# Layer 1 weight scaling and the edge-window validity test moved from the vector engine to GpSimd

A Trainium2 kernel in raw Bass, reviewed for correctness before it was run.

## The reference

~~~python
import numpy as np
import jax
import jax.numpy as jnp
def _softmax(x, axis=-1):
    return jax.nn.softmax(x, axis=axis)
def _gelu(x):
    return jax.nn.gelu(x, approximate=True)
def _silu(x):
    return jax.nn.silu(x)
def _sigmoid(x):
    return jax.nn.sigmoid(x)
def _layernorm(x, axis=-1, eps=1e-05):
    m = jnp.mean(x, axis=axis, keepdims=True)
    v = jnp.var(x, axis=axis, keepdims=True)
    return (x - m) / jnp.sqrt(v + eps)
def _scatter_add(tgt, idx, src, axis=0):
    return tgt.at[idx].add(src)
def _segment_sum(src, seg, n):
    return jax.ops.segment_sum(src, seg, n)
kernel_name = 'mk_gnn_resnorm_d1_gnn_r16_6e1e0a'
def setup_inputs(seed: int=0):
    np.random.seed(seed)
    _w = jnp.asarray
    def _rec_inputs():
        import jax
        import jax.numpy as jnp
        _gk = jax.random.key(seed)
        x = -0.0008691 + 1 * jax.random.normal(jax.random.fold_in(_gk, 1), (3125, 128), jnp.float32)
        _s = jax.random.randint(jax.random.fold_in(_gk, 2), (50000,), 0, 3125, jnp.int32)
        _d = jax.random.randint(jax.random.fold_in(_gk, 3), (50000,), 0, 3125, jnp.int32)
        _loop = jnp.arange(3125, dtype=jnp.int32)
        src = jnp.concatenate([_s, _d, _loop])
        dst = jnp.concatenate([_d, _s, _loop])
        _o = jnp.argsort(dst, stable=True)
        src = src[_o]
        dst = dst[_o]
        return (x, src, dst)
    x, src, dst = _rec_inputs()
    def _L0_gnn_setup():
        import jax, jax.numpy as jnp
        import numpy as np
        N = 625
        E = 10000
        IN = 128
        H1, C1 = (4, 128)
        H2, C2 = (2, 128)
        def transformer_conv(x, src, dst, Wq, bq, Wk, bk, Wv, bv, Ws, bs, H, C, concat):
            n = x.shape[0]
            q = (x @ Wq + bq).reshape(n, H, C)
            k = (x @ Wk + bk).reshape(n, H, C)
            v = (x @ Wv + bv).reshape(n, H, C)
            alpha = jnp.einsum('ehc,ehc->eh', q[dst], k[src]) / jnp.sqrt(jnp.float32(C))
            amax = jax.ops.segment_max(alpha, dst, num_segments=n)
            amax = jax.lax.stop_gradient(jnp.where(jnp.isfinite(amax), amax, 0.0))
            p = jnp.exp(alpha - amax[dst])
            denom = jax.ops.segment_sum(p, dst, num_segments=n) + 1e-16
            out = jax.ops.segment_sum(p[:, :, None] * v[src], dst, num_segments=n)
            out = out / denom[:, :, None]
            out = out.reshape(n, H * C) if concat else out.mean(axis=1)
            return out + x @ Ws + bs
        key = jax.random.key(seed)
        ks = jax.random.split(key, 20)
        w = lambda k, s: jax.random.normal(k, s, jnp.float32) * 0.02
        inp = {'x': jax.random.normal(ks[0], (N, IN), jnp.float32), 'edge_index': jax.random.randint(ks[1], (2, E), 0, N, jnp.int32), 'Wq1': w(ks[2], (IN, H1 * C1)), 'bq1': w(ks[3], (H1 * C1,)), 'Wk1': w(ks[4], (IN, H1 * C1)), 'bk1': w(ks[5], (H1 * C1,)), 'Wv1': w(ks[6], (IN, H1 * C1)), 'bv1': w(ks[7], (H1 * C1,)), 'Ws1': w(ks[8], (IN, H1 * C1)), 'bs1': w(ks[9], (H1 * C1,)), 'Wq2': w(ks[10], (H1 * C1, H2 * C2)), 'bq2': w(ks[11], (H2 * C2,)), 'Wk2': w(ks[12], (H1 * C1, H2 * C2)), 'bk2': w(ks[13], (H2 * C2,)), 'Wv2': w(ks[14], (H1 * C1, H2 * C2)), 'bv2': w(ks[15], (H2 * C2,)), 'Ws2': w(ks[16], (H1 * C1, C2)), 'bs2': w(ks[17], (C2,))}
        return inp
    _L0_gnn_all = _L0_gnn_setup()
    _L0_gnn_in = {k: v for k, v in _L0_gnn_all.items() if k in ('Wq1', 'bq1', 'Wk1', 'bk1', 'Wv1', 'bv1', 'Ws1', 'bs1', 'Wq2', 'bq2', 'Wk2', 'bk2', 'Wv2', 'bv2', 'Ws2', 'bs2')}
    del _L0_gnn_all
    return {'x': x, 'src': src, 'dst': dst, 'L0_gnn_Wq1': _L0_gnn_in['Wq1'], 'L0_gnn_bq1': _L0_gnn_in['bq1'], 'L0_gnn_Wk1': _L0_gnn_in['Wk1'], 'L0_gnn_bk1': _L0_gnn_in['bk1'], 'L0_gnn_Wv1': _L0_gnn_in['Wv1'], 'L0_gnn_bv1': _L0_gnn_in['bv1'], 'L0_gnn_Ws1': _L0_gnn_in['Ws1'], 'L0_gnn_bs1': _L0_gnn_in['bs1'], 'L0_gnn_Wq2': _L0_gnn_in['Wq2'], 'L0_gnn_bq2': _L0_gnn_in['bq2'], 'L0_gnn_Wk2': _L0_gnn_in['Wk2'], 'L0_gnn_bk2': _L0_gnn_in['bk2'], 'L0_gnn_Wv2': _L0_gnn_in['Wv2'], 'L0_gnn_bv2': _L0_gnn_in['bv2'], 'L0_gnn_Ws2': _L0_gnn_in['Ws2'], 'L0_gnn_bs2': _L0_gnn_in['bs2']}
def reference(x, src, dst, L0_gnn_Wq1, L0_gnn_bq1, L0_gnn_Wk1, L0_gnn_bk1, L0_gnn_Wv1, L0_gnn_bv1, L0_gnn_Ws1, L0_gnn_bs1, L0_gnn_Wq2, L0_gnn_bq2, L0_gnn_Wk2, L0_gnn_bk2, L0_gnn_Wv2, L0_gnn_bv2, L0_gnn_Ws2, L0_gnn_bs2):
    import jax
    import jax.numpy as jnp
    def _L0_gnn_ref(x, edge_index, Wq1, bq1, Wk1, bk1, Wv1, bv1, Ws1, bs1, Wq2, bq2, Wk2, bk2, Wv2, bv2, Ws2, bs2):
        import jax, jax.numpy as jnp
        import numpy as np
        N = 625
        E = 10000
        IN = 128
        H1, C1 = (4, 128)
        H2, C2 = (2, 128)
        def transformer_conv(x, src, dst, Wq, bq, Wk, bk, Wv, bv, Ws, bs, H, C, concat):
            n = x.shape[0]
            q = (x @ Wq + bq).reshape(n, H, C)
            k = (x @ Wk + bk).reshape(n, H, C)
            v = (x @ Wv + bv).reshape(n, H, C)
            alpha = jnp.einsum('ehc,ehc->eh', q[dst], k[src]) / jnp.sqrt(jnp.float32(C))
            amax = jax.ops.segment_max(alpha, dst, num_segments=n)
            amax = jax.lax.stop_gradient(jnp.where(jnp.isfinite(amax), amax, 0.0))
            p = jnp.exp(alpha - amax[dst])
            denom = jax.ops.segment_sum(p, dst, num_segments=n) + 1e-16
            out = jax.ops.segment_sum(p[:, :, None] * v[src], dst, num_segments=n)
            out = out / denom[:, :, None]
            out = out.reshape(n, H * C) if concat else out.mean(axis=1)
            return out + x @ Ws + bs
        src, dst = (edge_index[0], edge_index[1])
        h = transformer_conv(x, src, dst, Wq1, bq1, Wk1, bk1, Wv1, bv1, Ws1, bs1, H1, C1, True)
        h = jax.nn.relu(h)
        out = transformer_conv(h, src, dst, Wq2, bq2, Wk2, bk2, Wv2, bv2, Ws2, bs2, H2, C2, False)
        return out
    edge_index = jnp.stack([src, dst])
    x = _layernorm(x + _L0_gnn_ref(x, edge_index, L0_gnn_Wq1, L0_gnn_bq1, L0_gnn_Wk1, L0_gnn_bk1, L0_gnn_Wv1, L0_gnn_bv1, L0_gnn_Ws1, L0_gnn_bs1, L0_gnn_Wq2, L0_gnn_bq2, L0_gnn_Wk2, L0_gnn_bk2, L0_gnn_Wv2, L0_gnn_bv2, L0_gnn_Ws2, L0_gnn_bs2), axis=-1)
    return x
_drawn_inputs = setup_inputs
def setup_inputs(seed=0):
    import zlib
    import numpy as np
    out = dict(_drawn_inputs(seed))
    spreads = {}
    factors = {'L0_gnn_Wq1': 8.0,
     'L0_gnn_bq1': 8.0,
     'L0_gnn_Wk1': 8.0,
     'L0_gnn_bk1': 64.0,
     'L0_gnn_Wv1': 4.489,
     'L0_gnn_bv1': 7.583,
     'L0_gnn_bs1': 8.0,
     'L0_gnn_Wq2': 8.0,
     'L0_gnn_bq2': 40.597,
     'L0_gnn_Wk2': 8.0,
     'L0_gnn_bk2': 64.0,
     'L0_gnn_bv2': 4.539,
     'L0_gnn_bs2': 2.871}
    for name, (base, spread) in spreads.items():
        noise = np.random.default_rng([zlib.crc32(name.encode()), seed]).standard_normal(out[name].shape)
        drawn = base * np.exp(spread * noise) if base else spread * noise
        out[name] = jnp.asarray(drawn.astype(out[name].dtype))
    for name, factor in factors.items():
        out[name] = (out[name] * factor).astype(out[name].dtype)
    return out
~~~

## The kernel before

This version passed the check below.

Parts that the change does not touch are left out, as marked.

~~~python
import math
from contextlib import ExitStack
import concourse.bass as bass
import concourse.mybir as mybir
F32 = mybir.dt.float32
F16 = mybir.dt.float16
BF16 = mybir.dt.bfloat16
I32 = mybir.dt.int32
ALU = mybir.AluOpType
ACT = mybir.ActivationFunctionType
AX = mybir.AxisListType
N = 3125
TP = 125
NT = N // TP
C = 128
H1, H2 = 4, 2
E = 103125
CE = 125
NCH = E // CE
CG = 11
CP = NCH // CG
PT = 4
PW = PT * TP
PIECES = [(a, min(a + PW, N)) for a in range(0, N, PW)]
NP = len(PIECES)
JW = 4 * C
JPIECES = [(a, min(a + JW, N)) for a in range(0, N, JW)]
FB = 16
CUTS = ((0, 512), (512, 1024), (1024, 1536), (1536, 2048), (2048, 2432), (2432, 2816), (2816, N))
HALVES = ((0, 1), (2, 3))
ND = 4
NQ = len(CUTS) - ND
EXP_PARTS = ((0, 1), (2, 3), (4, 5, 6))
LEAD = 5
NORM_GROUPS = ((0, 12), (12, 23), (23, NT))
STORES_AT = {(14, 0): ((0, 6),), (14, 1): ((6, 12),), (24, 1): ((12, 18),), (NT, 0): ((18, 23), (23, NT))}
NORMS_AT = {(13, h, k): (6 * h + k - 1,) for h in range(2) for k in range(1, 7)}
NORMS_AT.update({(24, h, k): tuple(range(12 + 6 * h + k - 1, min(23, 12 + 6 * h + k))) for h in range(2) for k in range(1, 7)})
ROW_SPLIT = ((0, 112), (112, TP))
WD = 6
CB = 150
CA = -(-N // CB)
ROWS = WD * CA
WB = 6
KW = 2
PAIR = 2
BIG = 1.5 * 2.0 ** 23
NBAT = -(-N // (WD * WB))
WG = 5
NWP = WG * C
SLOTS = KW * C
PER_BANK = 512 // CB
BANKS_PER = WB // PER_BANK
PAIRS = 2
LARGEST_AFTER, LISTS_AFTER, BOUNDS_AT, SCALE_AFTER, ROOT_AT, KV_FROM, CHECK_AFTER = 1, 5, 4, 7, 8, 15, 17
LISTS_AT = (9, 10, 12, 13)
HOTS = 3
LOGS = 4
UNIT_BANKS = 3
SOON = 4
LOG_SPLIT = ((0, 112), (112, ROWS))
SLOW = 3
MID = 1600.0
FAR = 300.0
STEEP = 2.0 ** 100
NO_COUNT = 2.0 ** -60
SCALE = float(C) ** -0.5
TINY = 1e-30
NO_EDGE = 1e28
P_UP = 2.0 ** 14
LOG_P_UP = math.log(P_UP)
V_UP = 2.0 ** 12
EXPONENT = 0x7F800000
INVERSE = 254 << 23
EPS_DENOM = 1e-16
EPS_NORM = 1e-5
def wait(eng, sem, value):
    if not (isinstance(value, int) and value <= 0):
        eng.wait_ge(sem, value)
def blocks_in(cut):
    return range(cut[0] // C, -(-cut[1] // C))
def width_of(b):
    return min(C, N - b * C)
def build(nc, x, src, dst, Wq1, bq1, Wk1, bk1, Wv1, bv1, Ws1, bs1,
          Wq2, bq2, Wk2, bk2, Wv2, bv2, Ws2, bs2, out):
    mask_dram = nc.dram_tensor("mask_scratch", (NBAT * WB * WD, CA * CB), F32, kind="Internal").ap()
    hT_dram = nc.dram_tensor("hT_scratch", (C, H1, N), F32, kind="Internal").ap()
    with ExitStack() as ctx:
        def sb(name, shape, dt=F32):
            return ctx.enter_context(nc.sbuf_tensor(name, shape, dt))
        ident = sb("ident", [C, C])
        s_seen = ctx.enter_context(nc.semaphore("wait_seen"))
        h_max = sb("h_max", [C, H1, NT, 1])
        with ExitStack() as lay:
            def sb1(name, shape, dt=F32):
                return lay.enter_context(nc.sbuf_tensor(name, shape, dt))
# ... lines 97 to 111 left out
        with ExitStack() as lay:
            def sb2(name, shape, dt=F32):
                return lay.enter_context(nc.sbuf_tensor(name, shape, dt))
# ... lines 115 to 127 left out
class Scales:
    def __init__(self, nc, sb, sem, layer, H, KC, W, v_row, bias_cols, v_back, abs_w, up, bank, ident):
        self.nc, self.H, self.KC, self.W = nc, H, KC, W
        self.v_row, self.cols = v_row, bias_cols
        self.v_back, self.abs_w, self.bank, self.ident = v_back, abs_w, bank, ident
        self.top = sb(f"feature_max{layer}", [C, KC])
        self.top_b = sb(f"feature_max_b{layer}", [C, KC, C])
        self.abs_rows = sb(f"bias_rows{layer}", [C, 3, H * C])
        self.up = up
        names = ("abs_weights", "feature_bounds", "bounds_summed", "ratio", "root", "scales", "scale_columns", "scaled")
        (self.s_abs, self.s_top, self.s_bound, self.s_ratio, self.s_root, self.s_up, self.s_colp, self.s_scaled) = (
            sem(f"{n}_ready{layer}") for n in names)
    def magnitudes(self, act):
        for i in range(3):
            act.activation(self.abs_w[:, i, :, :], self.W[i][:, :, :], ACT.Abs).then_inc(self.s_abs, 1)
            act.activation(self.abs_rows[:, i, :], self.v_row[:, :] if i == 2 else self.abs_rows[:, i, :], ACT.Abs).then_inc(self.s_abs, 1)
    def root(self, act):
        act.wait_ge(self.s_ratio, 1)
        act.activation(self.up[:, 0, :], self.up[:, 0, :], ACT.Sqrt).then_inc(self.s_root, 1)
    def bounds(self, pe):
        pe.wait_ge(self.s_abs, 6)
        pe.wait_ge(self.s_top, 1)
        for i in range(3):
            for k in range(self.KC):
                last = pe.matmul(self.bank[i][:, 0:self.H * C], self.top_b[:, k, :], self.abs_w[:, i, k, :],
                                 start=k == 0, stop=k == self.KC - 1)
            last.then_inc(self.s_bound, 1)
    def columns(self, pe):
        pe.wait_ge(self.s_up, 1)
        for i in range(2):
            for h in range(self.H):
                n = i * self.H + h
                last = pe.matmul(self.bank[4][:, n:n + 1], self.up[0:1, i, h * C:(h + 1) * C], self.ident[0:1, 0:1],
                                 start=True, stop=True)
        last.then_inc(self.s_colp, 1)
    def largest(self, dve, link, features):
        link(dve.tensor_reduce(self.top[:, :], features, AX.XY, ALU.max, apply_absolute_value=True))
        dve.tensor_copy(self.top_b[:, :, :], self.top[:, :].unsqueeze(2).broadcast_to([C, self.KC, C])
                        ).then_inc(self.s_top, 1)
    def power(self, dve, link, to, of):
        link(dve.tensor_scalar(to.bitcast(I32), of.bitcast(I32), EXPONENT, None, ALU.bitwise_and))
    def inverse(self, dve, link, to, of, sem=None):
        link(dve.tensor_scalar(to.bitcast(I32), of.bitcast(I32), -1, INVERSE, ALU.mult, ALU.add), sem)
    def scale(self, dve, link):
        self.scale_bounds(dve, link)
        self.scale_weights(dve, link)
        self.scale_columns(dve, link)
    def scale_bounds(self, dve, link):
        up, bound, H = self.up, self.abs_rows, self.H
        for i in range(3):
            dve.wait_ge(self.s_bound, i + 1)
            ins = dve.scalar_tensor_tensor(bound[:, i, :], self.bank[i][:, 0:H * C], TINY, bound[:, i, :], ALU.max, ALU.add)
        link(ins)
        self.power(dve, link, up[:, 0, :], bound[:, 0, :])
        self.inverse(dve, link, up[:, 0, :], up[:, 0, :])
        dve.tensor_tensor(up[:, 0, :], bound[:, 1, :], up[:, 0, :], ALU.mult).then_inc(self.s_ratio, 1)
        self.power(dve, link, self.v_back[:, :], bound[:, 2, :])
        self.inverse(dve, link, up[:, 2, :], self.v_back[:, :])
        dve.tensor_scalar(self.v_back[:, :], self.v_back[:, :], 1.0 / (V_UP * P_UP), None, ALU.mult)
        link(dve.tensor_scalar(up[:, 2, :], up[:, 2, :], V_UP, None, ALU.mult))
    def scale_weights(self, dve, link):
        up, H = self.up, self.H
        dve.wait_ge(self.s_root, 1)
        self.power(dve, link, up[:, 0, :], up[:, 0, :])
        self.inverse(dve, link, up[:, 1, :], up[:, 0, :], self.s_up)
        for i in (0, 2, 1):
            w = self.W[i]
            factor = up[:, i, :].unsqueeze(1).broadcast_to([C, self.KC, H * C])
            dve.tensor_tensor(w[:, :, :], w[:, :, :], factor, ALU.mult).then_inc(self.s_scaled, 1)
        dve.tensor_tensor(self.v_row[:, :], self.v_row[:, :], up[:, 2, :], ALU.mult).then_inc(self.s_scaled, 1)
    def scale_columns(self, dve, link):
        H = self.H
        dve.wait_ge(self.s_colp, 1)
        for i in range(2):
            b = self.cols[i]
            dve.tensor_tensor(b[:, :], b[:, :], self.bank[4][:, i * H:(i + 1) * H], ALU.mult).then_inc(self.s_scaled, 1)
        self.wait_scaled(dve)
    def wait_weights(self, eng):
        eng.wait_ge(self.s_scaled, 2)
    def wait_rows(self, eng):
        eng.wait_ge(self.s_scaled, 4)
    def wait_scaled(self, eng):
        eng.wait_ge(self.s_scaled, 6)
def mask_and_projections(nc, x, src, dst, Wk, bk, Wv, bv, Wq, bq, Ws, bs,
                         ident, L, mask_dram):
    xT, KT, V = L["featT"], L["KT"], L["V"]
    with ExitStack() as ctx:
        def sb(name, shape, dt=F32):
            return ctx.enter_context(nc.sbuf_tensor(name, shape, dt))
        def sem(name):
            return ctx.enter_context(nc.semaphore(name))
        Wk_sb, Wv_sb = sb("Wk1_sb", [C, 1, H1 * C]), sb("Wv1_sb", [C, 1, H1 * C])
        bk_sb, bv_sb = sb("bk1_sb", [C, H1]), sb("bv1_sb", [C, H1 * C])
        abs_w = sb("abs_w1", [C, 3, 1, H1 * C])
        k_room = L["K_room"][:, :].bitcast(F32)
        xres = k_room[0:TP, 0:NT * C].rearrange("p (t c) -> p t c", c=C)
        up_at = (H1 - 1) * N
        up = k_room[:, up_at:up_at + 3 * H1 * C].rearrange("c (i n) -> c i n", i=3)
        minus = sb("minus_ident", [C, C], F16)
        hot = sb("hot", [C, HOTS, PAIR * WB * KW * (ROWS + CB)], BF16)
        rel = sb("rel", [C, 2, NWP * KW, 2], F16)
        row_iota, col_iota = sb("row_iota", [C, ROWS], F16), sb("col_iota", [C, CB], F16)
        log = sb("log", [ROWS, LOGS, WB * CB])
        zeros = sb("zeros", [1, 512], BF16)
        pick = sb("pick", [96, C], BF16)
# ... lines 233 to 235 left out
        bias_high = [k_room[0:96, bias_at + (2 + i) * 256:bias_at + (3 + i) * 256].bitcast(BF16) for i in range(2, 4)]
        tiny = sb("tiny", [ROWS, 1])
        last_i, last = sb("last_i", [CP, CG], I32), sb("last", [CP, CG])
        first_dst = sb("first_dst", [CP, NWP], F16)
# ... lines 240 to 248 left out
        got = [late(10, 3, I32)[:, 0:WG * SLOTS], late(13, 3, I32)[:, 0:WG * SLOTS]]
        digit = late(16, 3, F32)[:, 0:WG * SLOTS]
        row_v, col_v = late(19, 3, F32)[:, 0:WG * SLOTS], late(22, 3, F32)[:, 0:WG * SLOTS]
        probe = late(7, 2, I32)[:, 0:WG * CE]
        lower = late(0, 2, F32)[:, 0:WG * CE]
        valid = late(3, 3, F32)[:, 0:WG * SLOTS]
        ends_i = hot[0:CP, 1, 0:4 * CG * CE].bitcast(I32).rearrange("p (a n) -> p a n", a=2)
        ends_f = ends_i.bitcast(F32)
        high = hot[0:CP, 2, 0:2 * CG * CE].bitcast(F32)
        listed = rel[:, :, :, :].rearrange("e a n b -> e (a n b)").bitcast(F32)
        row_of, col_of = listed[0:CE, 0:NCH], listed[0:CE, NCH:2 * NCH]
        batch_iota = abs_w[0:CE, 0, 0, 0:WB * ROWS // 2].bitcast(F16)
        base = abs_w[0:CE, 1, 0, 0:NBAT]
        hot_flat = hot[0:CE, :, :].rearrange("e r n -> e (r n)")
        SH = WB * ROWS + CB
        slow_rows = [hot_flat[:, i * SH:i * SH + WB * ROWS] for i in range(2 * SLOW)]
        slow_cols = [hot_flat[:, i * SH + WB * ROWS:(i + 1) * SH] for i in range(2 * SLOW)]
        banks = ctx.enter_context(nc.psum_tensor("mask_banks", [C, 8, 512], F32))
        bank = [banks[:, i, :] for i in range(8)]
# ... lines 268 to 275 left out
        s_got = [[sem(f"window_{end}{n}_loaded") for n in range(WG)] for end in ("dst", "src")]
        s_list, s_lp = sem("edge_values_ready"), sem("edge_values_in_psum")
        s_rel = [sem("row_values_ready"), sem("column_values_ready")]
        s_in, s_inp, s_many = sem("inside_ready"), sem("inside_in_psum"), sem("many_ready")
        s_hot, s_cnt, s_log = sem("hot_ready"), sem("count_in_psum"), sem("logarithm_ready")
        s_stored = [sem(f"mask_stored{i}") for i in range(LOGS)]
        s_pad = sem("value_pad_cleared")
        s_part, s_parts = sem("bias_part_chain"), sem("bias_parts_ready")
        s_up, s_hi = sem("unit_in_psum"), sem("unit_hi_ready")
        s_lowp, s_lo = sem("unit_low_in_psum"), sem("unit_low_ready")
# ... lines 286 to 291 left out
        XG = 4
        x_groups = [range(a, min(a + XG, NT)) for a in range(0, NT, XG)]
        EG = 6
        e_groups = [(w, g, min(g + EG, CG)) for w in range(2) for g in range(0, CG, EG)]
        EB, LIST_BANKS, CHUNK_BANK = (5, 6), (7, 4), 4
        LOG_STORED = 16 * len(LOG_SPLIT)
        HALF = PAIR * WB * KW * ROWS
        CONSTS = 9
        KU = H1 * NP
        UNITS = KU + NT
# ... lines 302 to 323 left out
        LAST_AT = NBAT - 2
# ... lines 325 to 334 left out
        with nc.Block() as block:
            @block.sync
            def _(sp):
# ... lines 338 to 347 left out
                for i, b in enumerate((bk, bq)):
                    sp.dma_start(scales.abs_rows[:, i, :], b.partition_broadcast(C)).then_inc(s_rows, 16)
                sp.dma_start(bv_sb[:, :], bv.partition_broadcast(C)).then_inc(s_rows, 16)
                with nc.allow_non_contiguous_dma("small bias columns"):
# ... lines 352 to 365 left out
            def _(act):
# ... lines 367 to 374 left out
                def unit(m, part):
                    psum, *to = unit_parts(m)
                    act.wait_ge((s_up, s_lowp)[part], m + 1)
                    kind, t = order[m]
                    if kind == "V" and part == 0:
                        act.wait_ge(s_pad, 1)
                    if kind == "K":
                        h = t // NP
                        if h == H1 - 1:
                            act.wait_ge(s_parts, 6)
                        ins = act.activation(to[part], psum, ACT.Identity, bias=bk_sb[:, h:h + 1])
                    else:
# ... lines 387 to 397 left out
                for b in range(NBAT):
                    if b in LISTS_AT:
                        column_values(LISTS_AT.index(b) + 1)
                    if b == ROOT_AT:
                        scales.root(act)
                    if b == KV_FROM:
                        scales.wait_scaled(act)
                    logarithm(b)
                    if b in unit_of:
                        unit(unit_of[b], 0)
                    if low_of(b) is not None:
                        unit(low_of(b), 1)
                act.wait_ge(s_late, 32)
# ... lines 411 to 432 left out
            def _(pool):
# ... lines 434 to 443 left out
                pool.memset(tiny[:, :], NO_COUNT).then_inc(s_const, 1)
                pool.iota(row_iota[:, :], [[1, ROWS]], base=0, channel_multiplier=0,
                          allow_small_or_imprecise_dtypes=True).then_inc(s_const, 1)
                pool.iota(col_iota[:, :], [[1, CB]], base=0, channel_multiplier=0,
                          allow_small_or_imprecise_dtypes=True).then_inc(s_const, 1)
                pool.wait_ge(s_chunk, 1)
                def load_probe(n):
                    pool.indirect_dma_start(probe[:, n * CE:(n + 1) * CE], None, dst.rearrange("(c e) -> c e", e=CE),
                                            bass.IndirectOffsetOnAxis(ap=chunk_i[:, n:n + 1], axis=0)).then_inc(s_probe[n], 16)
                def load_slots(n):
                    for which, ends in enumerate((dst, src)):
                        pool.indirect_dma_start(got[which][:, n * SLOTS:(n + 1) * SLOTS], None,
                                                ends.rearrange("(e one) -> e one", one=1),
                                                bass.IndirectOffsetOnAxis(ap=start_i[:, n:n + 1], axis=0)
                                                ).then_inc(s_got[which][n], 16)
                load_probe(0)
                pool.wait_ge(s_chunk, 2)
                load_probe(1)
                pool.wait_ge(s_start, 1)
                load_slots(0)
                for n in range(2, WG):
                    load_probe(n)
                pool.wait_ge(s_start, 2)
                for n in range(1, WG):
                    load_slots(n)
                pool.wait_ge(s_ident, 1)
                pool.tensor_scalar(minus[:, :], ident[:, :], -1.0, None, ALU.mult).then_inc(s_minus, 1)
                pool.wait_ge(scales.s_bound, 3)
                pool.iota(batch_iota, [[1, WB * ROWS]], base=0, channel_multiplier=0,
                          allow_small_or_imprecise_dtypes=True).then_inc(s_const, 1)
                pool.iota(base, [[-WB * ROWS, NBAT]], base=0, channel_multiplier=0,
                          allow_small_or_imprecise_dtypes=True).then_inc(s_const, 1)
                pool.memset(pick[:, :], 0.0).then_inc(s_part, 1)
                pool.wait_ge(s_part, 1)
                for i in range(3):
                    pool.memset(pick[32 * i:32 * i + 1, :], 1.0).then_inc(s_parts, 1)
                scales.wait_rows(pool)
                pool.wait_ge(s_parts, 3)
                bias = bv_sb[0:96, :]
                pool.tensor_copy(bias_high[0], bias).then_inc(s_part, 1)
                pool.wait_ge(s_part, 2)
                pool.tensor_copy(bias_parts[0:32, :], bias_high[0][0:32, :]).then_inc(s_parts, 1)
                pool.tensor_tensor(bias_left, bias, bias_high[0], ALU.subtract).then_inc(s_part, 1)
                pool.wait_ge(s_part, 3)
                pool.tensor_copy(bias_high[1], bias_left).then_inc(s_part, 1)
                pool.wait_ge(s_part, 4)
                pool.tensor_copy(bias_parts[32:64, :], bias_high[1][32:64, :]).then_inc(s_parts, 1)
                pool.tensor_tensor(bias_parts[64:96, :], bias_left[64:96, :], bias_high[1][64:96, :], ALU.subtract).then_inc(s_parts, 1)
            @block.vector
            def _(dve):
                chain = [0]
                def link(ins, sem=None):
                    chain[0] += sem is None
                    ins.then_inc(sem or s_dve, 1)
                    dve.wait_ge(sem or s_dve, chain[0] if sem is None else 1)
                dve.memset(zeros[:, :], 0.0).then_inc(s_log, PAIRS)
                dve.memset(many[:, :], 0).then_inc(s_glog, PAIRS)
                dve.wait_ge(s_last, 16)
                link(dve.tensor_scalar(last[:, :], last_i[:, :], -MID, None, ALU.add))
                dve.wait_ge(s_const, 3)
                def chunks_below(w0, w1, g0, g1):
                    for g in range(g0, g1):
                        dve.tensor_scalar(below[:, g, w0 * C:w1 * C], first_dst[:, w0 * C:w1 * C], last[:, g:g + 1], None,
                                          ALU.is_gt).then_inc(s_below, 1)
                def first_chunks(w0, w1):
                    dve.wait_ge(s_chunkp, w1)
                    link(dve.tensor_scalar(chunk_f[:, w0:w1], chunks_psum(w0)[:, w0:w1], float(NCH - 1), None, ALU.min))
                    dve.tensor_copy(chunk_i[:, w0:w1], chunk_f[:, w0:w1]).then_inc(s_chunk, 1)
                chunks_below(0, 1, 0, CG)
                chunks_below(1, WG, 0, SOON)
                first_chunks(0, 1)
                chunks_below(1, WG, SOON, CG)
                first_chunks(1, WG)
                def first_slots(g0, g1):
                    for n in range(g0, g1):
                        dve.wait_ge(s_probe[n], 16)
                    G = g1 - g0
                    e0, e1 = g0 * CE, g1 * CE
                    link(dve.tensor_tensor(lower[:, e0:e1].rearrange("p (n e) -> p n e", n=G),
                                           probe[:, e0:e1].rearrange("p (n e) -> p n e", n=G),
                                           window_dst[:, g0:g1].unsqueeze(2).broadcast_to([C, G, CE]), ALU.is_lt))
                    link(dve.tensor_reduce(skip[:, g0:g1], lower[:, e0:e1].rearrange("p (n e) -> p n e", n=G), AX.X, ALU.add))
                    link(dve.scalar_tensor_tensor(skip[:, g0:g1], chunk_f[:, g0:g1], float(CE), skip[:, g0:g1], ALU.mult, ALU.add))
                    dve.tensor_scalar(start_i[:, g0:g1], skip[:, g0:g1], float(E - SLOTS), None, ALU.min).then_inc(s_start, 1)
                def slot_values(g0, g1):
                    for n in range(g0, g1):
                        for which in range(2):
                            dve.wait_ge(s_got[which][n], 16)
                    G = g1 - g0
                    a, b = g0 * SLOTS, g1 * SLOTS
                    link(dve.tensor_scalar(digit[:, a:b], got[1][:, a:b], 1.0 / CB, 0.5 / CB - 0.5, ALU.mult, ALU.add))
                    link(dve.tensor_scalar(digit[:, a:b], digit[:, a:b], BIG, BIG, ALU.add, ALU.subtract))
                    row3, dst3 = (v[:, a:b].rearrange("p (n e) -> p n e", n=G) for v in (row_v, got[0]))
                    link(dve.tensor_tensor(row3, dst3, window_dst[:, g0:g1].unsqueeze(2).broadcast_to([C, G, SLOTS]), ALU.subtract))
                    dve.scalar_tensor_tensor(row_v[:, a:b], row_v[:, a:b], float(CA), digit[:, a:b], ALU.mult, ALU.add).then_inc(s_list, 1)
                    dve.scalar_tensor_tensor(col_v[:, a:b], digit[:, a:b], -float(CB), got[1][:, a:b], ALU.mult, ALU.add).then_inc(s_list, 1)
                def row_values(n):
                    dve.wait_ge(s_lp, n + 1)
                    dve.tensor_scalar(window_values(0, n), psum_values(0), -FAR, FAR, ALU.max, ALU.min).then_inc(s_rel[0], 1)
                def hots(d):
# ... lines 544 to 547 left out
                    n = len(windows) * KW
                    for kind, (iota, width) in enumerate(((row_iota, ROWS), (col_iota, CB))):
                        values = rel[:, kind, windows[0] * KW:windows[0] * KW + n, :]
                        dve.tensor_tensor(
                            hot[:, d % HOTS, kind * HALF:kind * HALF + n * width].rearrange("e (n m two) -> e n m two", n=n, two=2),
                            iota[:, :].rearrange("e (m two) -> e m two", two=2).unsqueeze(1).broadcast_to([C, n, width // 2, 2]),
                            values.unsqueeze(2).broadcast_to([C, n, width // 2, 2]), ALU.is_equal).then_inc(s_hot, 1)
                first_slots(0, 1)
                slot_values(0, 1)
                row_values(0)
                dve.wait_ge(s_const, 7)
                for b in range(NBAT):
                    if b % PAIR == 0:
                        hots(b // PAIR)
                    if b == 0:
                        first_slots(1, WG)
                    if b == LARGEST_AFTER:
                        dve.wait_ge(s_xt, len(x_groups))
                        scales.largest(dve, link, xT[:, :, :].rearrange("c k (t n) -> c k t n", n=TP))
                    if b == LISTS_AFTER:
                        slot_values(1, WG)
                    if b - 1 in LISTS_AT:
                        row_values(LISTS_AT.index(b - 1) + 1)
                    if b == SCALE_AFTER:
                        dve.wait_ge(s_bias, 32)
                        scales.scale_bounds(dve, link)
                    if b == ROOT_AT + 1:
                        scales.scale_weights(dve, link)
                    if b == ROOT_AT + 5:
                        scales.scale_columns(dve, link)
                    if b == CHECK_AFTER:
                        link(dve.tensor_scalar(valid, row_v, float(ROWS), None, ALU.is_lt))
                        link(dve.scalar_tensor_tensor(valid, row_v, 0.0, valid, ALU.is_ge, ALU.mult))
                        dve.tensor_reduce(inside[:, :], valid, AX.X, ALU.add).then_inc(s_in, 1)
                    if b == CHECK_AFTER + 4:
                        dve.wait_ge(s_inp, 1)
                        dve.tensor_scalar(many[:, :], bank[CHUNK_BANK][0:1, 511:512], float(E), None, ALU.is_lt).then_inc(s_many, 1)
                        dve.memset(V[:, NT - 1, :, :, :], 0.0).then_inc(s_pad, 1)
                def ends_on_partitions(which):
                    for n, (of, g0, g1) in enumerate(e_groups):
                        if of == which:
                            dve.wait_ge(s_ep, n + 1)
                            to = (row_of, col_of)[which].rearrange("e (p g) -> e g p", g=CG)[:, g0:g1, :]
                            dve.tensor_copy(to, bank[EB[n % 2]][0:CE, 0:(g1 - g0) * CP].rearrange("e (g p) -> e g p", p=CP)
                                            ).then_inc(s_e, 1)
                dve.wait_ge(s_many, 1)
                is_many = dve.value_load(many[0:1, 0:1], min_val=0, max_val=1)
                with dve.If(is_many > 0):
                    dve.wait_ge(s_ends, 32)
                    dve.wait_ge(s_cnt, NBAT)
                    dve.wait_ge(s_const, CONSTS)
                    link(dve.tensor_scalar(high, ends_i[:, 1, :], 1.0 / CB, 0.5 / CB - 0.5, ALU.mult, ALU.add))
                    link(dve.tensor_scalar(high, high, BIG, BIG, ALU.add, ALU.subtract))
                    dve.scalar_tensor_tensor(ends_f[:, 0, :], ends_i[:, 0, :], float(CA), high, ALU.mult, ALU.add
                                             ).then_inc(s_ends_list, 1)
                    dve.scalar_tensor_tensor(ends_f[:, 1, :], high, -float(CB), ends_i[:, 1, :], ALU.mult, ALU.add
                                             ).then_inc(s_ends_list, 1)
                    for which in range(2):
                        ends_on_partitions(which)
                    dve.wait_ge(s_e, len(e_groups))
                    def general_hots(b, c, u):
                        for i in range(SLOW):
# ... lines 610 to 612 left out
                            ins = dve.tensor_scalar(slow_cols[u * SLOW + i], col_iota[0:CE, :], col_of[:, bass.ds(chunk, 1)],
                                                    None, ALU.is_equal)
                        ins.then_inc(s_ghot, 1)
                    with dve.Fori(0, NBAT) as b:
# ... lines 617 to 623 left out
            def _(pe):
# ... lines 625 to 631 left out
                def list_transposes(n):
                    pe.wait_ge(s_list, 2 if n == 0 else 4)
                    for i in range(2):
                        wait(pe, s_rel[i], n)
                    if n > 0:
                        pe.wait_ge(scales.s_ratio, 1)
                    for i, values in enumerate((row_v, col_v)):
                        for k in range(KW):
                            ins = pe.transpose(bank[LIST_BANKS[i]][:, k * C:(k + 1) * C],
                                               values[:, n * SLOTS + k * C:n * SLOTS + (k + 1) * C], ident[:, :])
                    ins.then_inc(s_lp, 1)
                def unit(m):
# ... lines 644 to 650 left out
                    else:
                        r = width_of(t)
                        pe.wait_ge(s_parts, 6)
                        pe.matmul(psum[0:r, :], xT[:, 0, t * C:t * C + r], Wv_sb[:, 0, :], start=True, stop=False,
                                  skip_group_check=True)
                        ins = pe.matmul(psum[0:r, :], pick[:, 0:r], bias_parts[:, :], start=False, stop=True,
                                        skip_group_check=True)
                    ins.then_inc(s_up, 1)
                def unit_low(m):
                    psum, hi, _ = unit_parts(m)
# ... lines 661 to 674 left out
                for b in range(NBAT):
# ... lines 676 to 695 left out
                    if b == KV_FROM:
                        scales.wait_weights(pe)
                        for kind in range(2):
                            pe.wait_ge(s_rel[kind], WG)
# ... lines 700 to 706 left out
                with pe.If(is_many > 0):
# ... lines 708 to 717 left out
                    def general_batch(b, u):
# ... lines 719 to 721 left out
                        CS = NCH // SLOW
# ... lines 723 to 742 left out
def projections2(nc, x, bs2, xres, Wk, bk, Wv, bv, Wq, bq, Ws, L, hT_dram, h_max, ident):
    hT, KT, V = L["featT"], L["KT"], L["V"]
    with ExitStack() as ctx:
        def sb(name, shape, dt=F32):
            return ctx.enter_context(nc.sbuf_tensor(name, shape, dt))
        def sem(name):
            return ctx.enter_context(nc.semaphore(name))
# ... lines 750 to 754 left out
        bank = [ctx.enter_context(nc.psum_tensor(f"proj_bank{i}", [C, 512], F32)) for i in range(5)]
# ... lines 756 to 765 left out
        with nc.Block() as block:
            @block.sync
            def _(sp):
# ... lines 769 to 771 left out
                for i, b in enumerate((bk, bq)):
                    sp.dma_start(scales.abs_rows[:, i, :], b.partition_broadcast(C)).then_inc(s_rows, 16)
                sp.dma_start(bv_sb[:, :], bv.partition_broadcast(C)).then_inc(s_rows, 16)
                for p, (a, b) in enumerate(JPIECES):
# ... lines 776 to 780 left out
            def _(act):
# ... lines 782 to 788 left out
                scales.root(act)
                scales.wait_scaled(act)
                for n in range(H2 * NP):
                    h, (a, b) = n % H2, JPIECES[n // H2]
# ... lines 793 to 808 left out
            def _(dve):
                chain = [0]
                def link(ins, sem=None):
                    chain[0] += sem is None
                    ins.then_inc(sem or s_dve, 1)
                    dve.wait_ge(sem or s_dve, chain[0] if sem is None else 1)
                link(dve.memset(V[:, NT - 1, :, :, :], 0.0))
                scales.largest(dve, link, h_max[:, :, :, :])
# ... lines 817 to 840 left out
            def _(pe):
                scales.bounds(pe)
                scales.columns(pe)
                scales.wait_weights(pe)
                n = 0
                for p, (a, b) in enumerate(JPIECES):
# ... lines 847 to 861 left out
def attention(nc, layer, H, KC, L, mask_dram, ident, s_seen, done=(), hT_dram=None, h_max=None, xres=None, y=None, stats=None, out=None):
    featT, KT, V, v_back, Wq, Ws, bq = (L[n] for n in ("featT", "KT", "V", "v_back", "Wq", "Ws", "bq"))
    W = H * C if layer == 1 else C
    with ExitStack() as ctx:
        def sb(name, shape, dt=F32):
            return ctx.enter_context(nc.sbuf_tensor(f"{name}_l{layer}", shape, dt))
        def bank(name):
            return ctx.enter_context(nc.psum_tensor(f"{name}_l{layer}", [C, 512], F32))
        def sem(name):
            return ctx.enter_context(nc.semaphore(f"{name}_l{layer}"))
        q_now = sb("q_now", [C, 2, TP])
        QT = sb("QT", [C, 2, 2, C], F16)
# ... lines 874 to 890 left out
        S = [bank(f"score{i}") for i in range(3)]
        T = [bank(f"transposed{i}") for i in range(2)]
# ... lines 893 to 914 left out
        EP = len(EXP_PARTS)
        FIRST = ((0, CUTS[1][1]), (CUTS[1][1], N))
        s_first = [sem("mask_first_a"), sem("mask_first_b")]
        PART_PIECES = ((0, 1), (2, 3), (4, 5), (6,)) if layer == 1 else ((0, 1, 2, 3), (4, 5, 6))
        MASK_PARTS = [(CUTS[pieces[0]][0], CUTS[pieces[-1]][1]) for pieces in PART_PIECES]
        CLEAR_AT = ({(0, 2): 0, (0, 5): 1, (1, 2): 2, (1, 5): 3, (2, 1): 4, (2, 4): 5, (2, 6): 6} if layer == 1 else
                    {(1, 1): 0, (1, 3): 1, (1, 4): 2, (1, 6): 3, (0, 1): 4, (0, 3): 5, (0, 5): 6})
        CLEAR_AHEAD = {p: 2 if layer == 2 and p in PART_PIECES[0] else 1 for p in range(NP)}
# ... lines 923 to 945 left out
        with nc.Block() as block:
# ... lines 947 to 1007 left out
            def _(pool):
# ... lines 1009 to 1022 left out
                def finish(t, h):
                    s = t * H + h
                    o = summed[:, h % 2, :]
                    pool.wait_ge(s_sum, s + 1)
                    pool.tensor_tensor(o, o, v_back[0:TP, h * C:(h + 1) * C], ALU.mult).then_inc(s_back, 1)
                    pool.wait_ge(s_w2, s + 1)
                    pool.wait_ge(s_back, s + 1).then_inc(s_seen, 1)
                    pool.tensor_scalar(o, o, weight[:, h % 2:h % 2 + 1], None, ALU.mult).then_inc(s_wtd, 1)
                    pool.wait_ge(s_skip, t + 1)
                    pool.wait_ge(s_wtd, s + 1)
# ... lines 1033 to 1130 left out
            def _(dve):
                def clear_mask(t, p):
# ... lines 1133 to 1138 left out
                    piece = mask[:, t % 2, a:b]
                    dve.scalar_tensor_tensor(piece, piece, STEEP, piece, ALU.mult, ALU.min).then_inc(s_cleared, 1)
                def masked_scores(s, h, p, parity):
                    a, b = CUTS[p]
# ... lines 1143 to 1152 left out
                    if p == NP - 1:
# ... lines 1154 to 1156 left out
                        wait(dve, s_w2, s - 1)
                        dve.tensor_scalar(neg_max[:, h % 2:h % 2 + 1], neg_top[:, :], LOG_P_UP, None, ALU.add).then_inc(s_max, 1)
                def low_part(s, h, q):
                    n = len(blocks_in(CUTS[ND + q]))
# ... lines 1161 to 1163 left out
                def weights(s, h, k):
# ... lines 1165 to 1167 left out
                    if k == 2:
                        dve.wait_ge(s_steps, 3 * s + 1)
                        dve.tensor_scalar(denom[:, :], all_total[:, :], (1.0 if layer == 1 else float(H2)) / P_UP,
                                          EPS_DENOM, ALU.mult, ALU.add).then_inc(s_steps, 1)
                    if k == 3:
                        dve.wait_ge(s_steps, 3 * s + 2)
                        dve.reciprocal(inv[:, :], denom[:, :]).then_inc(s_steps, 1)
                    if k == 4:
                        dve.wait_ge(s_steps, 3 * s + 3)
                        wait(dve, s_wtd, s - 1)
                        dve.tensor_scalar(weight[:, h % 2:h % 2 + 1], neg_max[:, h % 2:h % 2 + 1], NO_EDGE, inv[:, 0:1],
                                          ALU.is_lt, ALU.mult).then_inc(s_w2, 1)
                def value_sum(s, h):
                    dve.wait_ge(s_fv, ND * (s + 1))
# ... lines 1182 to 1200 left out
                def normed_rows(t):
                    g = next(n for n, (a, b) in enumerate(NORM_GROUPS) if a <= t < b)
                    dve.wait_ge(s_inv, g + 1)
                    dve.tensor_scalar(y[:, t, :], y[:, t, :], moments[:, t, 0:1], dev[:, t:t + 1],
                                      ALU.subtract, ALU.mult).then_inc(s_normed, 1)
                def tile(t, i, parity):
                    for h in range(H):
# ... lines 1208 to 1358 left out
_INS = ["x", "src", "dst"] + ["L0_gnn_" + a + b + n for n in "12" for a, b in
                              (("W", "q"), ("b", "q"), ("W", "k"), ("b", "k"), ("W", "v"), ("b", "v"), ("W", "s"), ("b", "s"))]
def kernel(**inputs):
# ... lines 1362 to 1367 left out
    for name in _INS:
        a = _np.ascontiguousarray(inputs[name])
        arrays[f"in_{name}"] = a
        args.append(nc.dram_tensor(f"in_{name}", a.shape, _mybir.dt.from_np(a.dtype), kind="ExternalInput").ap())
    args.append(nc.dram_tensor("out", (N, C), F32, kind="ExternalOutput").ap())
# ... lines 1373 to 1376 left out
~~~

## The change

The vector engine is the busy engine while the layer 1 edge mask is built, so work that need not run there is given to GpSimd. The multiplication of the three weight matrices and the value bias by their power-of-two scales becomes `multiply_weights(eng)`, which GpSimd runs in layer 1 and the vector engine still runs through `scale`. The test that marks which listed edge slots lie inside their window also moves to GpSimd, as two comparisons and a product. The vector engine keeps only the final `tensor_reduce` and waits for the product.

~~~diff
--- before.py
+++ after.py
@@ -170,8 +170,9 @@
         link(dve.tensor_scalar(to.bitcast(I32), of.bitcast(I32), -1, INVERSE, ALU.mult, ALU.add), sem)
     def scale(self, dve, link):
         self.scale_bounds(dve, link)
         self.scale_weights(dve, link)
+        self.multiply_weights(dve)
         self.scale_columns(dve, link)
     def scale_bounds(self, dve, link):
         up, bound, H = self.up, self.abs_rows, self.H
         for i in range(3):
@@ -189,16 +190,20 @@
         up, H = self.up, self.H
         dve.wait_ge(self.s_root, 1)
         self.power(dve, link, up[:, 0, :], up[:, 0, :])
         self.inverse(dve, link, up[:, 1, :], up[:, 0, :], self.s_up)
+    def multiply_weights(self, eng):
+        up, H = self.up, self.H
+        eng.wait_ge(self.s_up, 1)
         for i in (0, 2, 1):
             w = self.W[i]
             factor = up[:, i, :].unsqueeze(1).broadcast_to([C, self.KC, H * C])
-            dve.tensor_tensor(w[:, :, :], w[:, :, :], factor, ALU.mult).then_inc(self.s_scaled, 1)
-        dve.tensor_tensor(self.v_row[:, :], self.v_row[:, :], up[:, 2, :], ALU.mult).then_inc(self.s_scaled, 1)
+            eng.tensor_tensor(w[:, :, :], w[:, :, :], factor, ALU.mult).then_inc(self.s_scaled, 1)
+        eng.tensor_tensor(self.v_row[:, :], self.v_row[:, :], up[:, 2, :], ALU.mult).then_inc(self.s_scaled, 1)
     def scale_columns(self, dve, link):
         H = self.H
         dve.wait_ge(self.s_colp, 1)
+        self.wait_rows(dve)
         for i in range(2):
             b = self.cols[i]
             dve.tensor_tensor(b[:, :], b[:, :], self.bank[4][:, i * H:(i + 1) * H], ALU.mult).then_inc(self.s_scaled, 1)
         self.wait_scaled(dve)
@@ -476,8 +481,10 @@
                 pool.memset(pick[:, :], 0.0).then_inc(s_part, 1)
                 pool.wait_ge(s_part, 1)
                 for i in range(3):
                     pool.memset(pick[32 * i:32 * i + 1, :], 1.0).then_inc(s_parts, 1)
+                pool.wait_ge(s_parts, 3)
+                scales.multiply_weights(pool)
                 scales.wait_rows(pool)
                 pool.wait_ge(s_parts, 3)
                 bias = bv_sb[0:96, :]
                 pool.tensor_copy(bias_high[0], bias).then_inc(s_part, 1)
@@ -488,8 +495,14 @@
                 pool.tensor_copy(bias_high[1], bias_left).then_inc(s_part, 1)
                 pool.wait_ge(s_part, 4)
                 pool.tensor_copy(bias_parts[32:64, :], bias_high[1][32:64, :]).then_inc(s_parts, 1)
                 pool.tensor_tensor(bias_parts[64:96, :], bias_left[64:96, :], bias_high[1][64:96, :], ALU.subtract).then_inc(s_parts, 1)
+                pool.wait_ge(s_parts, 6)
+                pool.wait_ge(s_list, 4)
+                pool.tensor_scalar(valid, row_v, float(ROWS), None, ALU.is_lt).then_inc(s_part, 1)
+                pool.tensor_scalar(digit, row_v, 0.0, None, ALU.is_ge).then_inc(s_part, 1)
+                pool.wait_ge(s_part, 6)
+                pool.tensor_tensor(valid, valid, digit, ALU.mult).then_inc(s_part, 1)
             @block.vector
             def _(dve):
                 chain = [0]
                 def link(ins, sem=None):
@@ -575,10 +588,9 @@
                         scales.scale_weights(dve, link)
                     if b == ROOT_AT + 5:
                         scales.scale_columns(dve, link)
                     if b == CHECK_AFTER:
-                        link(dve.tensor_scalar(valid, row_v, float(ROWS), None, ALU.is_lt))
-                        link(dve.scalar_tensor_tensor(valid, row_v, 0.0, valid, ALU.is_ge, ALU.mult))
+                        dve.wait_ge(s_part, 7)
                         dve.tensor_reduce(inside[:, :], valid, AX.X, ALU.add).then_inc(s_in, 1)
                     if b == CHECK_AFTER + 4:
                         dve.wait_ge(s_inp, 1)
                         dve.tensor_scalar(many[:, :], bank[CHUNK_BANK][0:1, 511:512], float(E), None, ALU.is_lt).then_inc(s_many, 1)
~~~

## The check

The check is the build for the chip, then a run in the instruction-level simulator with its race detector on. The run must end, and the outputs must be finite and agree with the reference within bounds. The ways it can end:

A. it passes
B. a data race: two accesses to the same memory (SBUF, PSUM or DRAM) that nothing orders, a PSUM bank conflict among them
C. a semaphore race: a wait that different increments can meet, or an increment or clear that is not ordered with a wait and can change what the wait sees
D. deadlock or hang: instructions wait on each other for ever, whether the build finds the cycle, the simulator stops, or the run times out
E. NaN or inf turns up in an output or on the way
F. wrong values: finite, but they differ from the reference by more than the check allows
G. a read of memory that was never written or still holds another tile's data, or an access out of bounds
H. the build refuses the kernel: no space, an operand or instruction that the hardware rules do not allow, or a check of the builder such as low-precision accumulation
I. the chip stops the program with an error

## The review, before the run

**Scale factors, vector engine to GpSimd.** `up[:, 2, :]` and `up[:, 0, :]` are written under `link`. `up[:, 1, :]` is written last, by `self.inverse(..., self.s_up)`. `eng.wait_ge(self.s_up, 1)` therefore covers all three rows. The only other reader is PE in `columns`, so there is no conflict there.

**Weights and `v_row`, written in place.** ScalarE read them earlier in `magnitudes`. PE waits for `s_abs` 6 before it raises `s_bound`, and GpSimd has passed `pool.wait_ge(scales.s_bound, 3)`. The earlier reads are closed.

**`s_scaled`, the place that deserves the least trust, because two engines now raise it.** GpSimd adds 1 to 4, in the order k, v, q, `v_row`. The vector engine adds 5 and 6, only after the new `self.wait_rows(dve)`.
- PE's `wait_weights` (2) can be met only by k and v.
- `wait_rows` (4) can be met only by GpSimd's four.
- `wait_scaled` (6) needs all six.

Without the new wait, the column products could have filled an earlier count; with it they cannot. What PE used to inherit from the vector engine through count 2 still arrives, through `s_up` and GpSimd.

**`up` under K.** `up` shares `K_room` with head 3. ScalarE writes head 3 after `act.wait_ge(s_parts, 6)`. GpSimd reaches that count only after `scales.wait_rows(pool)`, so its reads of `up` are finished. PE's reads of `up` are covered by `wait_scaled(act)` at `KV_FROM`.

**Bias split.** `bv_sb` is now written and read by GpSimd. `scales.wait_rows(pool)` separates the two, so Q7 core skew does not matter.

**`s_part` counts.**
- `pick` gives 1, `bias_high[0]` 2, `bias_left` 3 and `bias_high[1]` 4.
- The new `valid` gives 5, `digit` 6 and the product 7.
- GpSimd waits for 6 before the product reads both, and the vector engine waits for 7 before the reduction. The numbers match.

**`digit` used again.** The vector engine raises `s_list` twice in each of two `slot_values` calls, 4 in all. The last increment is on the `col_v` operation, the last reader of `digit`. `pool.wait_ge(s_list, 4)` closes both the read of `row_v` and the overwrite of `digit`. PE transposes only read `row_v` and `col_v`.

**Later owner of this memory.** The `late` views appear to lie in V's tiles: 1280 words against three tiles of 512. ScalarE writes a V tile only after `s_pad`. That is raised after `s_inp`, which follows `s_in` from the reduction, which follows `s_part` 7. GpSimd's accesses to `valid`, `digit` and `row_v` all precede it. An earlier user of tiles 3 to 5, if any, is ordered through `s_up` at b = 9.

**Deadlock.** GpSimd needs `s_bound` (PE at about batch 4), `s_up` (vector engine at b = 9) and `s_list` (b = 5). The change adds waits of the vector engine for GpSimd at b = 13 (`ROOT_AT + 5`) and b = 17 (`CHECK_AFTER`). PE's `columns` needs only `s_up`. There is no cycle.

**Layer 2.** `scale` now calls `multiply_weights(dve)` between the two old halves, and `wait_rows(dve)` is met by its own four increments. The layer 2 call site is hidden. If it called the halves separately, `s_scaled` would stay at 0 and hang; the existence of `scale` speaks against that.

**Vector chain.** The two removed `link` calls come out of the counter at build time, so later chain waits stay consistent.

**Operand rules.** All moved operands are in SBUF, as the Trainium skill's PSUM page requires of GpSimd. The column products, which read `self.bank[4]`, stay on the vector engine. The dtype is fp32 and the broadcast axis has length 1 in layer 1. GpSimd already uses `tensor_scalar` and `tensor_tensor` with `mult`; only `is_lt` and `is_ge` are new there among the lines shown.

**Numerics.** The scales are powers of two, and the mask is a product of zeros and ones. Values are unchanged.

Chances: A 0.88, B 0.04, C 0.02, D 0.02, E 0.005, F 0.01, G 0.01, H 0.01, I 0.005.

Forecast: A

## The result

The version passed the check. It also gave the right result on a Trainium2 chip.

## An earlier try

An earlier version of this change failed with a semaphore race:

~~~text
SemaphoreRace: DVE (I-1209) increments semaphore 170:scaled_ready1 from 4 to 5 and is not ordered after Pool (I-1039)'s wait for it >= 4, which can be met by Pool (I-1034) (incremented it to 1), Pool (I-1035) (incremented it to 2), Pool (I-1036) (incremented it to 3), Pool (I-1037) (incremented it to 4) and also by Pool (I-1034) (incremented it to 1), Pool (I-1035) (incremented it to 2), Pool (I-1036) (incremented it to 3) and this update: on hardware the wait may pass after either.
~~~

From that version to this one:

~~~diff
--- before.py
+++ after.py
@@ -196,18 +196,19 @@
         eng.wait_ge(self.s_up, 1)
         for i in (0, 2, 1):
             w = self.W[i]
             factor = up[:, i, :].unsqueeze(1).broadcast_to([C, self.KC, H * C])
             eng.tensor_tensor(w[:, :, :], w[:, :, :], factor, ALU.mult).then_inc(self.s_scaled, 1)
         eng.tensor_tensor(self.v_row[:, :], self.v_row[:, :], up[:, 2, :], ALU.mult).then_inc(self.s_scaled, 1)
     def scale_columns(self, dve, link):
         H = self.H
         dve.wait_ge(self.s_colp, 1)
+        self.wait_rows(dve)
         for i in range(2):
             b = self.cols[i]
             dve.tensor_tensor(b[:, :], b[:, :], self.bank[4][:, i * H:(i + 1) * H], ALU.mult).then_inc(self.s_scaled, 1)
         self.wait_scaled(dve)
     def wait_weights(self, eng):
         eng.wait_ge(self.s_scaled, 2)
     def wait_rows(self, eng):
         eng.wait_ge(self.s_scaled, 4)
     def wait_scaled(self, eng):
~~~

## Which parts matter

Each of these was run through the same check:

- the change without its part at lines 492 to 580 (from `@block.vector`) of the kernel before: passed the check

## Why

**The shared count `s_scaled`, which the earlier try decides.** Before the change, the vector engine made all six increments itself. Now GpSimd makes the first four in `multiply_weights` (weights k, v, q, then `v_row`), and the vector engine makes two in `scale_columns`. GpSimd then waits for 4 in `scales.wait_rows(pool)` before it splits `bv_sb`, which is `v_row` in layer 1.

The earlier try had no `self.wait_rows(dve)`. The vector engine raises `s_up` at b = 9 (`ROOT_AT + 1`) and enters `scale_columns` at b = 13 (`ROOT_AT + 5`). There it waited only for `s_colp`. PE raises that after `pe.wait_ge(self.s_up, 1)`, so it says nothing of GpSimd's products.

A column product could therefore bring the count from 3 to 4 while the `v_row` product was still running. GpSimd could then have split a bias not yet fully scaled. The tool names this combination: three Pool increments "and this update". With the added line, the vector engine increments only after all four of GpSimd's. Count 4 then has one meaning, and so do 2 and 6. That line is the only difference between the failing try and the passing version.

**`up`.** The three rows are finished when `s_up` is raised, because the last writes of rows 0 and 2 go through `link` before the write of row 1 that raises it; the ratio and its square root in row 0 are awaited before that through `s_ratio` and `s_root`. `up` lies in the room of head 3 of K. ScalarE writes that head after `act.wait_ge(s_parts, 6)`. GpSimd reaches 6 only after `scales.wait_rows(pool)`, when its last read of `up` is done.

**`bv_sb` inside GpSimd.** The product and the bias split are now both on GpSimd, whose program order alone is not a barrier between its cores. `scales.wait_rows(pool)` stands between the two, so the order does not rest on the partition layout.

**The validity test.** The four old increments of `s_part` are followed by `valid` (5), `digit` (6) and the product (7). GpSimd makes all seven. `pool.wait_ge(s_part, 6)` stands before the product, and `dve.wait_ge(s_part, 7)` stands before `tensor_reduce`. A wait for 6 on the vector engine would have let the reduction read `valid` while the product was writing it (not run).

`digit` is borrowed from `slot_values`. Its two calls raise `s_list` to 4, and the last increment sits on the `col_v` operation, the last reader of `digit`. A wait for 3 would have left that read open (not run). The result is unchanged: the old code multiplied the same two comparisons.

**Waiting across engines.** The change makes the vector engine wait for GpSimd at b = 13 and at b = 17 (`CHECK_AFTER`). What GpSimd needs before those points comes earlier in the vector engine's code: `s_list` at b = 5 and `s_up` at b = 9. PE's `bounds`, which GpSimd also needs, was already awaited by the vector engine in `scale_bounds` at b = 7. No cycle forms.

**What the runs leave open.** The change without its validity part passed, so the weight move stands alone. The validity part without the weight move was not run. One wait looks redundant as printed: the second `pool.wait_ge(s_parts, 3)`, which repeats the first after `wait_rows`. Leaving it out was not run. No run shows a gain in time.

## On a chip

The version gave the right result on a Trainium2 chip, but a right result there shows only the timings of that run. The Trainium skill's GPSIMD page says that consecutive GpSimd instructions do not order its cores against each other. The code answers this with a wait at each new dependence inside GpSimd, `wait_rows` and `s_part` 6.

## The review in hindsight

The forecast was right. The step that decided it was the count of `s_scaled` by engine: "GpSimd adds 1 to 4, in the order k, v, q, `v_row`. The vector engine adds 5 and 6, only after the new `self.wait_rows(dve)`." The review named this as the place deserving the least trust and stated the slip that the earlier try then showed: "Without the new wait, the column products could have filled an earlier count".

It stopped short of the consequence, which is that GpSimd's wait for 4 could pass before `v_row` was scaled. The conclusion does not need it.

The check of `digit` through the last increment of `s_list`, and of `s_part` up to 7, agrees with the pass. The run without the validity part adds that the weight move does not depend on that part; the review did not claim otherwise. The layer 2 call of `scale` was rightly marked as resting on lines that are left out, and the passing run closes that doubt.

## What to carry to other kernels

When work moves to another engine but keeps its semaphore, write down which engine makes each increment, and ask of every wait whether a different set of increments could reach its value. If two engines raise one count and some wait is for less than the full total, check that their increments are ordered; here the later engine first waits for all of the earlier one's. A wait on some other result does not stand in for that unless that result itself comes after those increments, which `s_colp` here did not. Where the work lands on GpSimd, program order does not order its cores against each other, so give each dependence between its own instructions a wait.
